# A change to a kernel

A Trainium2 kernel in raw Bass. Each change is traced through the code before it is run; then its result is given, and at the end why.

## The inputs

From the reference program:

~~~python
kernel_name = 'mk_gnn_preln_d2_gnn_r8_f8fe67'
~~~

The reference program's inputs, by name, type and shape:

~~~text
x: float32 [6250, 256]
src: int32 [100000]
dst: int32 [100000]
edge_type_2: int32 [100000]
L0_gnn_mask_embed: float32 [256]
L0_gnn_Wl: float32 [3, 256, 256]
L0_gnn_Wr: float32 [3, 256, 256]
L0_gnn_b: float32 [3, 256]
L0_gnn_gamma: float32 [3, 256]
L0_gnn_beta: float32 [3, 256]
L0_gnn_rmean: float32 [3, 256]
L0_gnn_rvar: float32 [3, 256]
L1_gnn_W_rel: float32 [2, 256, 256]
L1_gnn_b_rel: float32 [2, 256]
L1_gnn_W_ih: float32 [1024, 256]
L1_gnn_b_ih: float32 [1024]
L1_gnn_b_hh: float32 [1024]
L1_gnn_W1: float32 [128, 256]
L1_gnn_b1: float32 [128]
L1_gnn_W2: float32 [128, 128]
L1_gnn_b2: float32 [128]
L1_gnn_W3: float32 [256, 128]
L1_gnn_b3: float32 [256]
~~~

## The kernel

This version passes the check below. Parts that the changes do not touch are left out, as marked.

~~~python
from contextlib import ExitStack
from math import ceil, floor, sqrt
import concourse.bass as bass
from concourse import mybir
F32 = mybir.dt.float32
I32 = mybir.dt.int32
U8 = mybir.dt.uint8
ALU = mybir.AluOpType
ACT = mybir.ActivationFunctionType
AX = mybir.AxisListType
N, E, D = 6250, 100000, 256
P = 128
KD = D // P
TN = 125
TILES = N // TN
LAYERS = 3
EPS = 1e-5
W = D + 2
CHUNKS = -(-E // P)
BLOCKS = -(-CHUNKS // P)
CP = BLOCKS * P
FULL = E // (P * P)
LASTC = CHUNKS - 1 - FULL * P
LASTE = E - (CHUNKS - 1) * P
FAR = 16384.0
J = 18
SMAX = CHUNKS - J
R = 64
RPAD = 66
JP = 20
GRP = 2
XB = 5
STEPS = TILES // XB
PA = 112
FG = 16
FGROUPS = -(-CHUNKS // FG)
FROW0 = RPAD - FG
PER_TILE = E / P / TILES
SPREAD, SLACK = 0.05, 2.0
ROWS_EVERY, ROWS_FROM = 44, 70
ROW_CHUNKS = [*range(ROWS_FROM, CHUNKS, ROWS_EVERY), CHUNKS - 1]
NRC = len(ROW_CHUNKS)
OWN_ROWS = {1: (8, 24), 2: (12, 8, 12), 3: (12, 4, 8)}
OWN_SLOTS = {1: 4, 2: 2, 3: 2}
OWN_SEMS = 4
LOAD = 16
def own_last(L, m):
    return ((m + 1) * P - 1) // sum(OWN_ROWS[L])
def own_begin(L, m):
    return m * P // sum(OWN_ROWS[L])
def own_chunks(L):
    every = ceil(P / sum(OWN_ROWS[L]) * PER_TILE)
    for c0 in range(every, CHUNKS):
        cs = list(range(c0, CHUNKS - J - 12, every))
        if all(s_high(own_last(L, m) + 2) + J <= c and c not in ROW_CHUNKS for m, c in enumerate(cs)):
            break
    u = OWN_SLOTS[L]
    assert all(last_reader(cs[m - u]) <= own_begin(L, m) for m in range(u, len(cs)))
    return every, cs
ROW_SEMS = 8
LU = 4
assert TN * TILES == N and FGROUPS * FG <= CP and FROW0 * W >= TILES * W and LASTE < P
def s_low(t):
    return min(SMAX, max(0, ceil(PER_TILE * t - 0.5 - sqrt(SPREAD * t * (TILES - t) + SLACK) - 1e-3)))
def s_high(t):
    return min(SMAX, floor(PER_TILE * t - 0.5 + sqrt(SPREAD * t * (TILES - t) + SLACK) + 1e-3))
HEADS, LATES = 2, 2
HEAD = s_low(HEADS)
STORED = TILES - LATES
FROM = STORED * TN
LG = 3
LGROUPS = [range(c, min(c + LG, HEAD)) for c in range(0, HEAD, LG)]
LT0, LSTEP = 14, 2
NFIRST = 8
LAST_UNITS = TILES - 5
RELS = 8192.0
def late_group(t):
    return (t - LT0) // LSTEP if t >= LT0 and (t - LT0) % LSTEP == 0 and (t - LT0) // LSTEP < len(LGROUPS) else -1
def heads_of(c):
    return [t for t in range(HEADS) if s_low(t) <= c <= s_high(t) + J - 1]
TAIL0 = CHUNKS // GRP * GRP - (GRP if CHUNKS % GRP == 0 else 0)
GROUPS_OF = [list(range(c, c + GRP)) for c in range(0, TAIL0, GRP)]
GROUPS_OF += [list(range(c, min(c + 2, CHUNKS))) for c in range(TAIL0, CHUNKS, 2)]
MAIN = TAIL0 // GRP
NROWS = R // GRP + len(GROUPS_OF) - MAIN
GROUP_OF = {c: g for g, cs in enumerate(GROUPS_OF) for c in cs}
def shift(L):
    return R // 2 * (L % 2)
def rows_sem(L, c):
    g = GROUP_OF[c]
    return (g + shift(L) // GRP) % (R // GRP) if g < MAIN else R // GRP + g - MAIN
def gathered(L, cs):
    return 16 * len([c for c in cs if c not in by_rows(L)])
def rows_count(L, c):
    mine = rows_sem(L, c)
    return sum(gathered(i, cs) for i in range(L + 1) for g, cs in enumerate(GROUPS_OF)
               if rows_sem(i, cs[0]) == mine and (i, g) <= (L, GROUP_OF[c]))
def row_slot(m):
    return R + m % (RPAD - R)
def slot(L, c):
    return row_slot(ROW_CHUNKS.index(c)) if c in ROW_CHUNKS else (c + shift(L)) % R
def rows_in(m):
    return LASTE if ROW_CHUNKS[m] == CHUNKS - 1 else P
def own_count(L, m):
    return sum(16 * P for i in OWN_CHUNKS for r in range(len(OWN_CHUNKS[i]))
               if r % OWN_SEMS == m % OWN_SEMS and (i, r) <= (L, m))
def row_count(L, m):
    return sum(16 * rows_in(r) for i in range(L + 1) for r in range(NRC)
               if r % ROW_SEMS == m % ROW_SEMS and (i, r) <= (L, m))
UNITS = []
for c0 in range(0, CHUNKS, LU):
    UNITS.append((c0, [c for c in range(c0, min(c0 + LU, CHUNKS)) if c not in ROW_CHUNKS]))
    UNITS += [(c, [c]) for c in range(c0, min(c0 + LU, CHUNKS)) if c in ROW_CHUNKS]
def units_to(c):
    return max(u + 1 for u, (_, cs) in enumerate(UNITS) if min(cs) <= c)
def units_of(t):
    first, last = (units_to(min(s_high(i) + J - 1, CHUNKS - 1)) if i >= 0 else 0 for i in (t - 1, t))
    return range(first, last)
def last_reader(c):
    return max(t for t in range(TILES) if s_low(t) <= c)
OWN_EVERY = {i: own_chunks(i)[0] for i in OWN_ROWS}
OWN_CHUNKS = {i: own_chunks(i)[1] for i in OWN_ROWS}
def by_rows(L):
    return ROW_CHUNKS + OWN_CHUNKS.get(L, [])
def freed_by(L, c):
    if c >= R:
        return L * TILES + last_reader(c - R) + 1
    held = max(i for i in range(CHUNKS) if (i + shift(L - 1)) % R == (c + shift(L)) % R)
    return (L - 1) * TILES + last_reader(held) + 1
def gnn(nc, x, src, dst, rel, mask_embed, Wl, Wr, b, gamma, beta, rmean, rvar,
        WrelT, b_rel, WihT, b_ih, b_hh, W1T, b1, W2T, b2, W3T, b3, out):
    ctx = ExitStack()
    with ctx:
        ctx.enter_context(nc.allow_non_contiguous_dma(reason="bias columns and row ends: a few elements"))
        def sb(name, shape, dt=F32):
            return ctx.enter_context(nc.sbuf_tensor(name, shape, dt))
        def sem(name):
            return ctx.enter_context(nc.semaphore(name))
        H = [nc.dram_tensor(f"h{i}_dram", (N, D), F32, kind="Internal").ap() for i in range(LAYERS)]
        MSG = nc.dram_tensor("msg_dram", (2 * N, D), F32, kind="Internal").ap()
        msg_nrd = MSG.rearrange("(n r) d -> n r d", r=2)
        ident = sb("ident", [P, P])
        ones = sb("ones", [P, P])
        bound = sb("bound", [P, TILES + 1])
        eps_col = sb("eps_col", [P, 1])
        trow = sb("trow", [1, TILES])
        wl = sb("wl", [P, LAYERS, KD, D])
        wr = sb("wr", [P, LAYERS, KD, D])
        zrow = sb("zrow", [1, LAYERS * D])
        wrel = sb("wrel", [P, 2, KD, D])
        brelc = sb("brelc", [P, 2, KD])
        brelr = sb("brelr", [1, 2, D])
        wih = sb("wih", [P, KD, 4 * D])
        bihc = sb("bihc", [P, 2, 8])
        w1 = sb("w1", [P, KD, P])
        w2 = sb("w2", [P, P])
        w3 = sb("w3", [P, D])
        b12 = sb("b12", [P, 2])
        b3r = sb("b3r", [1, D])
        idx0 = sb("idx0", [P, CP], I32)
        idx1 = sb("idx1", [P, CP], I32)
        dstf = sb("dstf", [P, CP])
        poff = sb("poff", [32 * LAYERS + 1, TILES * JP], I32)
        srow = sb("srow", [1, TILES], I32)
        flags = sb("flags", [1, 1], I32)
        both = sb("both", [P, RPAD * W + 3840])
        ring = both[:, 0:RPAD * W]
        Hs = sb("Hs", [P, TILES * D])
        onehot = sb("onehot", [P, 2, J, TN])
        rdeg = sb("rdeg", [P, TILES])
        aggn = sb("aggn", [P, 2, D])
        xt = sb("xt", [P, 2, D])
        tT = sb("tT", [P, 2, 4, TN])
        stat = sb("stat", [P, 2, 12])
        idx_st = sb("idx_st", [P, FG], I32)
        idx_first = sb("idx_first", [P, NFIRST], I32)
        ust = sb("ust", [P, 2, LU, 6])
        umv = sb("umv", [P, 2, LU, 2])
        usc = sb("usc", [P, 2, 2, LU])
        sidx = sb("sidx", [32 * 3 + len(OWN_CHUNKS[3]), 2, P], I32)
        sidx_sp = sidx[0:NRC, :, :]
        sidx_own = {i: sidx[32 * i:32 * i + len(OWN_CHUNKS[i]), :, :] for i in OWN_CHUNKS}
        lns = sb("lns", [TN, XB, 6])
        lnm = sb("lnm", [TN, XB, 3])
        scr = both[:, RPAD * W:RPAD * W + 3840]
        def cut(at, n):
            return scr[:, at:at + n]
        hn = cut(0, D)
        tTh = cut(256, 2 * TN).rearrange("p (k n) -> p k n", k=2)
        y1 = cut(506, 4 * TN).rearrange("p (k n) -> p k n", k=4)
        msg = cut(1006, 4 * D).rearrange("p (q r d) -> p q r d", q=2, r=2)
        gate = cut(0, 6 * TN).rearrange("p (k n) -> p k n", k=6)
        cc = cut(750, 2 * TN).rearrange("p (k n) -> p k n", k=2)
        ct = cut(1000, 2 * TN).rearrange("p (k n) -> p k n", k=2)
        hid = cut(1250, 2 * TN).rearrange("p (k n) -> p k n", k=2)
        z12 = cut(1500, 2 * TN).rearrange("p (k n) -> p k n", k=2)
        ot = cut(1750, 2 * D).rearrange("p (q d) -> p q d", q=2)
        late_dst = cut(0, LG * HEADS * TN).rearrange("p (c h n) -> p c h n", h=HEADS, n=TN)
        late_src = cut(LG * HEADS * TN, 4 * LG * TN).rearrange("p (i c n) -> p i c n", i=4, n=TN)
        edge_row = [cut(2262 + HEAD * k, HEAD).bitcast(I32) for k in range(2)]
        own_at = {i: [(0 if i == 1 else 2320) + D * u for u in range(OWN_SLOTS[i])] for i in OWN_SLOTS}
        src_rel, is_late = cut(2400, HEAD), cut(2440, HEAD)
        late_of = cut(2840, 4 * HEADS * TN).rearrange("p (i h n) -> p i h n", i=4, h=HEADS)
        assert LG * (HEADS + 4) * TN <= 2300 and HEAD <= 40 and LATES * 2 == 4 and LATES <= STORED
        bn = wih[:, :, :].rearrange("p k n -> p (k n)")[:, 0:2 * LAYERS * D].rearrange("p (k d) -> p k d", k=2)
        bnrow = scr[0:1, 0:2 * LAYERS * D].rearrange("p (k d) -> p k d", k=2)
        maskb = xt[0:TN, 1, :]
        hot_flat = onehot[:, :, :, :].rearrange("p q j n -> p (q j n)")
        def edge_block(k, dt=None):
            a = hot_flat[:, k * CP:(k + 1) * CP]
            if dt is not None:
                a = a.bitcast(dt)
            return a.rearrange("p (j e) -> p j e", e=P)
        ei_dst, ei_src, ei_rel = (edge_block(k, I32) for k in range(3))
        ef_dst, ef_src = edge_block(3), edge_block(4)
        e_late = (STEPS - 2) * XB * D
        junk = Hs[:, e_late:e_late + BLOCKS * (P - 1)].rearrange("p (j e) -> p j e", e=P - 1)
        ef_msg = Hs[:, e_late + XB * D:e_late + XB * D + CP].rearrange("p (j e) -> p j e", e=P)
        before = cut(2 * CP, TILES * BLOCKS).rearrange("p (t j) -> p t j", j=BLOCKS)
        until = cut(2 * CP + 350, TILES * BLOCKS).rearrange("p (t j) -> p t j", j=BLOCKS)
        bad = cut(2 * CP + 700, 1)
        row = [scr[0:1, 2 * CP + 710 + 50 * k:2 * CP + 760 + 50 * k] for k in range(6)]
        fl = scr[0:1, 2 * CP + 1010:2 * CP + 1020]
        jrow = scr[0:1, 2 * CP + 1020:2 * CP + 1020 + 450]
        slot_of = wrel[0:32 * LAYERS + 1, :, :, :].rearrange("p r k n -> p (r k n)")[:, 0:CHUNKS].bitcast(I32)
        assert 2 * CP + 1470 <= 3840 and TILES * BLOCKS == 350
        ht = hot_flat[:, J * TN:J * TN + D]
        acc = ring
        ps = [ctx.enter_context(nc.psum_tensor(f"ps{q}", [P, 512], F32)) for q in range(2)]
        pA = ctx.enter_context(nc.psum_tensor("pA", [P, 512], F32))
        pB = ctx.enter_context(nc.psum_tensor("pB", [P, 512], F32))
        pC = ctx.enter_context(nc.psum_tensor("pC", [P, 512], F32))
        pD = ctx.enter_context(nc.psum_tensor("pD", [P, 512], F32))
        pE = ctx.enter_context(nc.psum_tensor("pE", [P, 512], F32))
        pI = ctx.enter_context(nc.psum_tensor("pI", [P, 512], F32))
# ... lines 236 to 256 left out
        N_EARLY, N_LATE = 16 * len(early_w), 16 * len(late_w)
        N_CONST = 6
# ... lines 259 to 353 left out
        def ready(eng, s, n):
            if n > 0:
                eng.wait_ge(s, n)
        def held(eng, s, n):
            eng.wait_ge(s, n)
            if not isinstance(n, int):
                eng.sem_inc(g_held, 1)
        def flag_of(eng):
            eng.wait_ge(s_tab, 1)
            return eng.value_load(flags[0:1, 0:1], min_val=0, max_val=1)
        def hs(t):
            return Hs[0:TN, bass.ds(t * D, D)]
        def stored(t):
            return s_st[t % 2] if t < STORED else s_end
        def all_stored(eng, L):
            for q in range(2):
                eng.wait_ge(s_st[q], 32 * L * STORED // 2)
            eng.wait_ge(s_end, 32 * LATES * L)
        def buffer_stored(eng, L, t):
            if t < 2:
                eng.wait_ge(s_end, 32 * LATES * L)
            else:
                eng.wait_ge(s_st[t % 2], 32 * (L * STORED // 2 + t // 2))
        def store_rows(eng, to, frm, t, landed):
            eng.dma_start(to[bass.ds(t * TN, PA)], frm[0:PA]).then_inc(landed, 16)
            eng.dma_start(to[bass.ds(t * TN + PA, TN - PA)], frm[PA:TN]).then_inc(landed, 16)
        def pe_turn(pe, L, k, q, h):
            pe.wait_ge(s_aggn, k + 1)
            for m in range(4 if L < LAYERS else 2):
                frm = aggn[0:TN, q, (m % 2) * P:(m % 2 + 1) * P] if m < 2 else h[:, (m % 2) * P:(m % 2 + 1) * P]
                i = pe.transpose(pA[:, m * TN:(m + 1) * TN], frm, ident[0:TN, 0:TN])
            i.then_inc(s_tr, 1)
        def pe_z(pe, L, k, q):
            pe.wait_ge(s_trc, k + 1)
            for m in range(4):
                w = (wl if m < 2 else wr)[:, L, m % 2, :]
                pe.matmul(pB[0:TN, 0:D], tT[:, q, m, :], w, start=(m == 0), stop=False)
            pe.matmul(pB[0:TN, 0:D], ones[0:1, 0:TN], zrow[0:1, L * D:(L + 1) * D],
                      start=False, stop=True).then_inc(s_z, 1)
        def pe_turn_h(pe, t):
            pe.wait_ge(s_hn, t + 1)
            for m in range(2):
                i = pe.transpose(pE[:, m * TN:(m + 1) * TN], hn[0:TN, m * P:(m + 1) * P], ident[0:TN, 0:TN])
            i.then_inc(s_trh, 1)
        def pe_y1(pe, t):
            pe.wait_ge(s_trhc, t + 1)
            for c in range(4):
                r, m = c // 2, c % 2
                for k in range(2):
                    i = pe.matmul(pC[:, c * TN:(c + 1) * TN], wrel[:, r, k, m * P:(m + 1) * P],
                                  tTh[:, k, :], start=(k == 0), stop=(k == 1))
            i.then_inc(s_y1, 1)
        def pe_y2(pe, t):
            pe.wait_ge(s_y1c, t + 1)
            for r in range(2):
                o = pD[0:TN, r * D:(r + 1) * D]
                for k in range(2):
                    pe.matmul(o, y1[:, 2 * r + k, :], wrel[:, r, k, :], start=(k == 0), stop=False)
                i = pe.matmul(o, ones[0:1, 0:TN], brelr[0:1, r, :], start=False, stop=True)
            i.then_inc(s_y2, 1)
        def pe_gates(pe, k, q):
            pe.wait_ge(s_trc, k + 1)
            for c, g in enumerate((0, 1, 4, 5, 6, 7)):
                o = pB[:, c * TN:(c + 1) * TN] if c < 4 else pC[:, (c - 4) * TN:(c - 3) * TN]
                for m in range(2):
                    i = pe.matmul(o, wih[:, m, g * P:(g + 1) * P], tT[:, q, m, :],
                                  start=(m == 0), stop=(m == 1))
                if c == 3:
                    i.then_inc(s_zin, 1)
            i.then_inc(s_z, 1)
        def pe_w1(pe, t):
            pe.wait_ge(s_hid, t + 1)
            for m in range(2):
                i = pe.matmul(pD[:, 0:TN], w1[:, m, :], hid[:, m, :], start=(m == 0), stop=(m == 1))
            i.then_inc(s_w1, 1)
        def pe_w2(pe, t):
            pe.wait_ge(s_w1c, t + 1)
            pe.matmul(pD[:, P:P + TN], w2[:, :], z12[:, 0, :], start=True, stop=True).then_inc(s_w2, 1)
        def pe_w3(pe, t):
            pe.matmul(pE[0:TN, 0:D], ones[0:1, 0:TN], b3r[0:1, :], start=True, stop=False)
            pe.wait_ge(s_w2c, t + 1)
            pe.matmul(pE[0:TN, 0:D], z12[:, 1, :], w3[:, :], start=False, stop=True).then_inc(s_w3, 1)
        def act_turned(a, L, k, q):
            a.wait_ge(s_tr, k + 1)
            n = 4 if L < LAYERS else 2
            a.copy(tT[:, q, 0:n, :], pA[:, 0:n * TN].rearrange("p (k n) -> p k n", k=n)).then_inc(s_trc, 1)
        def act_norm(a, t, q, h):
            a.wait_ge(s_var, t * 2 + 2)
            a.activation(stat[0:TN, q, 8:9], stat[0:TN, q, 7:8], ACT.Sqrt, bias=eps_col[0:TN, :])\
                .then_inc(s_sd, 1)
            a.wait_ge(s_nrm, t * 2 + 2)
            a.activation(hn[0:TN, :], h, ACT.Relu, bias=stat[0:TN, q, 10:11], scale=stat[0:TN, q, 9:10])\
                .then_inc(s_hn, 1)
        def act_turned_h(a, t):
            a.wait_ge(s_trh, t + 1)
            a.copy(tTh[:, :, :], pE[:, 0:2 * TN].rearrange("p (k n) -> p k n", k=2)).then_inc(s_trhc, 1)
        def act_y1(a, t):
            a.wait_ge(s_y1, t + 1)
            for c in range(4):
                i = a.activation(y1[:, c, :], pC[:, c * TN:(c + 1) * TN], ACT.Relu,
                                 bias=brelc[:, c // 2, c % 2:c % 2 + 1])
            i.then_inc(s_y1c, 1)
        def act_y2(a, t, q):
            a.wait_ge(s_y2, t + 1)
            a.activation(msg[0:TN, q, :, :], pD[0:TN, :].rearrange("p (r d) -> p r d", r=2), ACT.Relu)\
                .then_inc(s_y2c, 1)
        def act_gates(a, k, t):
            a.wait_ge(s_zin, t + 1)
            for c, (g, f) in enumerate(((0, ACT.Sigmoid), (1, ACT.Sigmoid), (4, ACT.Tanh),
                                        (5, ACT.Tanh), (6, ACT.Sigmoid), (7, ACT.Sigmoid))):
                p = pB[:, c * TN:(c + 1) * TN] if c < 4 else pC[:, (c - 4) * TN:(c - 3) * TN]
                if c == 4:
                    a.wait_ge(s_z, k + 1)
                i = a.activation(gate[:, c, :], p, f, bias=bihc[:, 0, g:g + 1])
            i.then_inc(s_gatec, 1)
            a.wait_ge(s_cell, t + 1)
            a.activation(ct[:, :, :], cc[:, :, :], ACT.Tanh).then_inc(s_cellt, 1)
        def act_w1(a, t):
            a.wait_ge(s_w1, t + 1)
            a.activation(z12[:, 0, :], pD[:, 0:TN], ACT.Relu, bias=b12[:, 0:1]).then_inc(s_w1c, 1)
        def act_w2(a, t):
            a.wait_ge(s_w2, t + 1)
            a.activation(z12[:, 1, :], pD[:, P:P + TN], ACT.Relu, bias=b12[:, 1:2]).then_inc(s_w2c, 1)
        def dve_degree(v, t, count):
            inv = rdeg[0:TN, bass.ds(t, 1)]
            v.tensor_scalar(inv, count, 1.0, None, ALU.max).then_inc(s_deg, 1)
            held(v, s_deg, t * 2 + 1)
            v.reciprocal(inv, inv).then_inc(s_deg, 1)
            v.wait_ge(s_deg, t * 2 + 2)
        def dve_aggn(v, L, t, q, total):
            inv = rdeg[0:TN, bass.ds(t, 1)]
            if L < LAYERS:
                v.tensor_scalar(aggn[0:TN, q, :], total, inv, None, ALU.mult).then_inc(s_aggn, 1)
            else:
                v.tensor_copy(aggn[0:TN, q, :], total).then_inc(s_aggn, 1)
        def dve_new(v, k, t):
            v.wait_ge(s_z, k + 1)
            v.scalar_tensor_tensor(hs(t), pB[0:TN, 0:D], 0.0, hs(t), ALU.max, ALU.add).then_inc(s_new, 1)
        def dve_x1(v, k, t, q, qx):
            v.wait_ge(s_z, k + 1)
            v.tensor_tensor(pB[0:TN, 0:D], pB[0:TN, 0:D], xt[0:TN, qx, :], ALU.add).then_inc(s_add, 1)
            v.wait_ge(s_add, t + 1)
            v.tensor_tensor(hs(t), pB[0:TN, 0:D], hs(t), ALU.add).then_inc(s_new, 1)
            held(v, s_new, k + 1)
            v.bn_stats(stat[0:TN, q, 0:6], hs(t)).then_inc(s_var, 1)
            held(v, s_var, t * 2 + 1)
            v.bn_aggr(stat[0:TN, q, 6:8], stat[0:TN, q, 0:6]).then_inc(s_var, 1)
        def dve_norm(v, t, q):
            held(v, s_sd, t + 1)
            v.reciprocal(stat[0:TN, q, 9:10], stat[0:TN, q, 8:9]).then_inc(s_nrm, 1)
            v.wait_ge(s_nrm, t * 2 + 1)
            v.scalar_tensor_tensor(stat[0:TN, q, 10:11], stat[0:TN, q, 6:7], -1.0, stat[0:TN, q, 9:10],
                                   ALU.mult, ALU.mult).then_inc(s_nrm, 1)
        def dve_cells(v, t):
            v.wait_ge(s_gatec, t + 1)
            v.tensor_tensor(cc[:, :, :], gate[:, 0:2, :], gate[:, 2:4, :], ALU.mult).then_inc(s_cell, 1)
        def dve_hidden(v, t):
            v.wait_ge(s_cellt, t + 1)
            v.tensor_tensor(hid[:, :, :], gate[:, 4:6, :], ct[:, :, :], ALU.mult).then_inc(s_hid, 1)
        def dve_out(v, t, q):
            v.wait_ge(s_w3, t + 1)
            v.tensor_tensor(ot[0:TN, q, :], pE[0:TN, 0:D], hs(t), ALU.add).then_inc(s_new, 1)
# ... lines 516 to 520 left out
            def load_x(q):
                for p0, p1 in ((0, PA), (PA, TN)):
                    sp.dma_start(hsv[p0:p1, q * XB:(q + 1) * XB, :], xv[q, p0:p1, :, :]).then_inc(s_x[q], 16)
# ... lines 524 to 590 left out
            def iota(ap, pattern, base, cm):
                g.iota(ap, pattern=pattern, base=base, channel_multiplier=cm,
                       allow_small_or_imprecise_dtypes=True).then_inc(s_const, 1)
# ... lines 594 to 599 left out
            def gather(L, c, table, idx):
                at = slot(L, c) * W
                g.indirect_dma_start(ring[:, at:at + D], None, table,
                                     bass.IndirectOffsetOnAxis(idx[:, c:c + 1], 0))\
                    .then_inc(s_rows[rows_sem(L, c)], 16)
# ... lines 605 to 651 left out
        def _(a):
            def edges(ei, of, landed):
                a.dma_start(ei[:, 0:FULL, :], of[0:FULL * P * P].rearrange("(j p e) -> p j e", p=P, e=P))\
                    .then_inc(landed, 16)
            def edge_ends(ei, of, landed):
                a.dma_start(ei[0:LASTC, FULL, :], of[FULL * P * P:(CHUNKS - 1) * P]
                            .rearrange("(p e) -> p e", e=P)).then_inc(landed, 16)
                a.dma_start(ei[LASTC:LASTC + 1, FULL, 0:LASTE], of[(CHUNKS - 1) * P:E]
                            .rearrange("(a e) -> a e", a=1)).then_inc(landed, 16)
            tables = ((ei_src, src, s_e_src), (ei_dst, dst, s_e_dst), (ei_rel, rel, s_e_rel))
            for table in tables:
                edges(*table)
            a.wait_ge(s_pad, 3)
            for table in tables:
                edge_ends(*table)
            for k, of in enumerate((src, rel)):
                e0 = (ROWS_FROM + 1 - ROWS_EVERY) * P
                a.dma_start(sidx_sp[NRC - 1:NRC, k, :], of[E - P:E].rearrange("(a e) -> a e", a=1))\
                    .then_inc(s_sidx_in, 16)
                a.dma_start(sidx_sp[0:NRC - 1, k, :], of[e0:e0 + (NRC - 1) * ROWS_EVERY * P]
                            .rearrange("(m c e) -> m c e", c=ROWS_EVERY, e=P)[:, ROWS_EVERY - 1, :])\
                    .then_inc(s_sidx_in, 16)
                for i, cs in OWN_CHUNKS.items():
                    e0 = (cs[0] + 1 - OWN_EVERY[i]) * P
                    if k == 0 or i == LAYERS:
                        a.dma_start(sidx_own[i][:, k, :], of[e0:e0 + len(cs) * OWN_EVERY[i] * P]
                                    .rearrange("(m c e) -> m c e", c=OWN_EVERY[i], e=P)[:, OWN_EVERY[i] - 1, :])\
                            .then_inc(s_sidx_in, 16)
            a.wait_ge(s_e_src, 48)
            a.copy(ef_src, ei_src).then_inc(s_f_src, 1)
            for turned, frm, to, done in ((s_t_src, (pA, pB), idx0, s_idx0), (s_t_msg, (pC, pD), idx1, s_idx1)):
                a.wait_ge(turned, 1)
                a.copy(to[:, 0:512], frm[0][:, 0:512]).then_inc(done, 1)
                a.copy(to[:, 512:CP], frm[1][:, 0:CP - 512]).then_inc(done, 1)
            a.wait_ge(s_const, N_CONST + 2)
            def norm_rows(q):
                a.wait_ge(s_lnstat, q + 1)
                a.activation(lnm[:, :, 2:3], lnm[:, :, 1:2], ACT.Sqrt, bias=eps_col[0:TN, :]).then_inc(s_lnsq, 1)
                a.wait_ge(s_lnr, q + 1)
                for i in range(XB):
                    t = q * XB + i
                    done = a.activation(hs(t), hs(t), ACT.Relu, bias=lnm[:, i, 0:1], scale=lnm[:, i, 2:3])
                done.then_inc(s_lnh, 1)
            def fold_root():
                a.wait_ge(s_early, N_EARLY)
                a.activation(pC[:, 0:512], bn[:, 0, 0:512], ACT.Sqrt, bias=eps_col[:, :]).then_inc(s_bnsq, 1)
                a.activation(pD[:, 0:256], bn[:, 0, 512:768], ACT.Sqrt, bias=eps_col[:, :]).then_inc(s_bnsq, 1)
            def unit_root(u):
                a.wait_ge(s_uv, u + 1)
                ready(a, s_lnc, u - 1)
                a.activation(usc[:, u % 2, 0, :], umv[:, u % 2, :, 1], ACT.Sqrt, bias=eps_col[:, :]).then_inc(s_usq, 1)
            def unit_rows(u):
                c0, cs = UNITS[u]
                a.wait_ge(s_ur, u + 1)
                for c in cs:
                    rows = ring[:, slot(0, c) * W:slot(0, c) * W + D]
                    i = a.activation(rows, rows, ACT.Relu, bias=usc[:, u % 2, 1, c - c0:c - c0 + 1],
                                     scale=usc[:, u % 2, 0, c - c0:c - c0 + 1])
                i.then_inc(s_lnc, 1)
            def units(us):
                for u in us:
                    if u == us[0]:
                        unit_root(u)
                    if u + 1 in us:
                        unit_root(u + 1)
                    unit_rows(u)
            def own_rows(L, t, place):
                if L not in OWN_CHUNKS:
                    return
                nodes, table = (N, (x, H[1], H[2])[L]) if L < LAYERS else (2 * N, MSG)
                flat = table.rearrange("(a n) d -> a (n d)", a=1).bitcast(U8)
                at = t * sum(OWN_ROWS[L]) + sum(OWN_ROWS[L][:place])
                end = min(at + OWN_ROWS[L][place], P * len(OWN_CHUNKS[L]))
                if t == 0 and place == 0:
                    all_stored(a, L)
                while at < end:
                    m, p0 = at // P, at % P
                    n = min(end - at, P - p0, LOAD)
                    at += n
                    at0 = own_at[L][m % OWN_SLOTS[L]]
                    if p0 == 0 and m >= OWN_SLOTS[L]:
                        a.wait_ge(s_agg, L * TILES + last_reader(OWN_CHUNKS[L][m - OWN_SLOTS[L]]) + 1)
                    _, rows = nc.values_load_multi_w_load_instructions(
                        sidx_own[L][m:m + 1, L // LAYERS, p0:p0 + n], engines=(mybir.EngineType.Activation,),
                        min_val=0, max_val=(nodes - 1) * 4 * D,
                        skip_runtime_bounds_check_because="the indices of the edges' sources")
                    for e in range(n):
                        a.dma_start(scr[p0 + e:p0 + e + 1, at0:at0 + D].bitcast(U8),
                                    flat[:, bass.ds(rows[e], 4 * D)]).then_inc(s_own[m % OWN_SEMS], 16)
            general = flag_of(a)
            a.wait_ge(s_sidx, 5)
            with a.If(general == 0):
                norm_rows(0)
                units(units_of(0)[:3])
                fold_root()
                units(units_of(0)[3:])
                units(units_of(1))
                for L in range(LAYERS + 1):
                    if L == LAYERS - 1:
                        a.wait_ge(s_late, N_LATE)
                    if L == LAYERS:
                        a.wait_ge(s_bih, 1)
                    for t in range(TILES):
                        k = L * TILES + t
                        q = k % 2
                        if L == 1 and t == 1:
                            a.wait_ge(s_off, TILES)
                            for to, frm in late_w:
                                a.dma_start(to, frm).then_inc(s_late, 16)
                        if L == LAYERS - 2 and t == TILES - 2:
                            for u in range(2):
                                a.dma_start(xt[0:TN, u, :], x[u * TN:(u + 1) * TN, :]).then_inc(s_xt[u], 16)
                        ready(a, s_z, k - 1)
                        act_turned(a, L, k, q)
                        own_rows(L, t, 0)
                        if L == 0 and t + 1 < STEPS:
                            norm_rows(t + 1)
                        if L == 0 and late_group(t - 2 * LSTEP) == len(LGROUPS) - 1:
                            a.wait_ge(s_lmm, len(LGROUPS))
                            for i, p in ((0, pC), (2, pD)):
                                a.copy(late_of[0:TN, i:i + 2, :, :].rearrange("p i h n -> p (i h n)"),
                                       p[0:TN, 0:2 * HEADS * TN]).then_inc(s_lof, 1)
                        if L == 0 and t >= LAST_UNITS:
                            a.wait_ge(s_new, k + 1)
                            store_rows(a, H[1], Hs[:, t * D:(t + 1) * D], t, stored(t))
                        if L == 0 and t + 2 < TILES:
                            units(units_of(t + 2))
                        if L == LAYERS - 1:
                            ready(a, s_trh, t)
                            act_norm(a, t, q, hs(t))
                            ready(a, s_y1, t)
                            act_turned_h(a, t)
                            own_rows(L, t, 1)
                            ready(a, s_y2, t)
                            act_y1(a, t)
                            own_rows(L, t, 2)
                            if t + 2 < TILES:
                                a.wait_ge(s_add, t + 1)
                                a.dma_start(xt[0:TN, t % 2, :], x[(t + 2) * TN:(t + 3) * TN, :])\
                                    .then_inc(s_xt[t % 2], 16)
                            if t >= 2:
                                buffer_stored(a, L, t)
                            act_y2(a, t, q)
                            a.wait_ge(s_y2c, t + 1)
                            store_rows(a, msg_nrd, msg[:, q, :, :], t, stored(t))
                        elif L == 0 and t >= LAST_UNITS:
                            continue
                        elif L < LAYERS:
                            a.wait_ge(s_new, k + 1)
                            store_rows(a, H[L + 1], Hs[:, t * D:(t + 1) * D], t, stored(t))
                            own_rows(L, t, 1)
                        else:
                            ready(a, s_hid, t)
                            if t == 0:
                                a.wait_ge(s_end, 32 * LATES * LAYERS)
                            act_gates(a, k, t)
                            ready(a, s_w2, t)
                            act_w1(a, t)
                            ready(a, s_w3, t)
                            act_w2(a, t)
                            own_rows(L, t, 1)
                            a.wait_ge(s_new, k + 1)
                            store_rows(a, out, ot[:, q, :], t, stored(t))
                            own_rows(L, t, 2)
            with a.If(general > 0):
                for q in range(STEPS):
                    norm_rows(q)
                fold_root()
                a.wait_ge(s_fold, 1)
                for to, frm in late_w:
                    a.dma_start(to, frm).then_inc(s_late, 16)
                for L in range(LAYERS + 1):
                    if L == LAYERS - 1:
                        a.wait_ge(s_late, N_LATE)
                    if L == LAYERS:
                        a.wait_ge(s_bih, 1)
                        a.wait_ge(s_idx1, 2)
                    idx = idx0 if L < LAYERS else idx1
                    with a.Fori(0, FGROUPS) as i:
                        a.wait_ge(g_grp, i + (L * FGROUPS + 1))
                        a.copy(idx_st[:, :], idx[:, bass.ds(i * FG, FG)]).then_inc(g_idx, 1)
                    with a.Fori(0, TILES) as t:
                        k = t + L * TILES
                        a.wait_ge(g_done, k + 1)
                        act_turned(a, L, k, 0)
                        if L == LAYERS - 1:
                            act_norm(a, t, 0, hs(t))
                            act_turned_h(a, t)
                            act_y1(a, t)
                            act_y2(a, t, 0)
                        if L == LAYERS:
                            act_gates(a, k, t)
                            act_w1(a, t)
                            act_w2(a, t)
        @block.vector
        def _(v):
            dv = 0
            def step(i):
                nonlocal dv
                i.then_inc(s_dv, 1)
                dv += 1
            def own():
                v.wait_ge(s_dv, dv)
            v.wait_ge(s_e_dst, 48)
            v.tensor_copy(ef_dst, ei_dst).then_inc(s_f_dst, 1)
            v.wait_ge(s_e_src, 48)
            v.wait_ge(s_e_rel, 48)
            v.scalar_tensor_tensor(ef_msg, ei_src, 2.0, ei_rel, ALU.mult, ALU.add).then_inc(s_f_msg, 1)
            v.wait_ge(s_f_dst, 1)
            v.scalar_tensor_tensor(junk, ef_dst[:, :, 0:P - 1], 1.0, ef_dst[:, :, 1:P], ALU.mult, ALU.is_gt,
                                   accum_out=bad).then_inc(s_cnt, 1)
            v.wait_ge(s_const, N_CONST + 2)
            v.tensor_tensor(before, ef_dst[:, :, P - 1:P].rearrange("p j a -> p a j")
                            .to_broadcast([P, TILES, BLOCKS]),
                            bound[:, 0:TILES].unsqueeze(2).to_broadcast([P, TILES, BLOCKS]), ALU.is_lt)\
                .then_inc(s_cnt, 1)
            v.tensor_tensor(until, ef_dst[:, :, 0:1].rearrange("p j a -> p a j").to_broadcast([P, TILES, BLOCKS]),
                            bound[:, 1:TILES + 1].unsqueeze(2).to_broadcast([P, TILES, BLOCKS]), ALU.is_lt)\
                .then_inc(s_cnt, 1)
            def norm_rows(q):
                v.wait_ge(s_x[q], 32)
                ready(v, s_lnh, q)
                for i in range(XB):
                    step(v.bn_stats(lns[:, i, :], hs(q * XB + i)))
                own()
                for i in range(XB):
                    last = v.bn_aggr(lnm[:, i, 0:2], lns[:, i, :])
                last.then_inc(s_lnstat, 1)
                v.wait_ge(s_lnsq, q + 1)
                step(v.reciprocal(lnm[:, :, 2:3], lnm[:, :, 2:3]))
                own()
                v.scalar_tensor_tensor(lnm[:, :, 0:1], lnm[:, :, 0:1], -1.0, lnm[:, :, 2:3],
                                       ALU.mult, ALU.mult).then_inc(s_lnr, 1)
            v.wait_ge(s_t_dst, 1)
            v.tensor_copy(dstf[:, 0:512], ps[0][:, 0:512]).then_inc(s_dstf, 1)
            v.tensor_copy(dstf[:, 512:CP], ps[1][:, 0:CP - 512]).then_inc(s_dstf, 1)
            first_of, last_of, span, far_off, drift, limit = row
# ... lines 889 to 958 left out
            with v.If(general == 0):
                def hot(k):
                    t = k % TILES
                    ready(v, s_agg, k - 1)
                    s = v.value_load(srow[0:1, t:t + 1], min_val=0, max_val=SMAX)
                    if k < TILES:
                        v.tensor_copy(poff[:, t * JP:t * JP + J], slot_of[:, bass.ds(s, J)]).then_inc(s_off, 1)
                    v.scalar_tensor_tensor(
                        onehot[:, k % 2, :, :],
                        dstf[:, bass.ds(s, J)].unsqueeze(2).to_broadcast([P, J, TN]), bound[:, t:t + 1],
                        pI[:, 0:TN].unsqueeze(1).to_broadcast([P, J, TN]),
                        ALU.subtract, ALU.is_equal).then_inc(s_hot, 1)
                un = 0
                slots = ring[:, :].rearrange("p (r w) -> p r w", w=W)
                def unit_stats(u):
                    nonlocal un
                    c0, cs = UNITS[u]
                    for c in cs:
                        if c in ROW_CHUNKS:
                            m = ROW_CHUNKS.index(c)
                            v.wait_ge(s_row[m % ROW_SEMS], row_count(0, m))
                        else:
                            v.wait_ge(s_rows[rows_sem(0, c)], rows_count(0, c))
                        v.bn_stats(ust[:, u % 2, c - c0, :], ring[:, slot(0, c) * W:slot(0, c) * W + D]).then_inc(s_un, 1)
                        un += 1
                    v.wait_ge(s_un, un)
                    for c in cs:
                        i = v.bn_aggr(umv[:, u % 2, c - c0, :], ust[:, u % 2, c - c0, :])
                    i.then_inc(s_uv, 1)
                def unit_scales(u):
                    nonlocal un
                    c0, cs = UNITS[u]
                    n = len(cs) if cs[0] in ROW_CHUNKS else min(LU, CHUNKS - c0)
                    root, shift = usc[:, u % 2, 0, 0:n], usc[:, u % 2, 1, 0:n]
                    marks = slots[:, slot(0, cs[0]) if n == 1 else c0 % R:, D + 1][:, 0:n]
                    v.tensor_scalar(marks, idx0[:, c0:c0 + n], 0, None, ALU.is_equal).then_inc(s_un, 1)
                    un += 1
                    v.wait_ge(s_usq, u + 1)
                    ready(v, s_lnc, u - 1)
                    v.reciprocal(root, root).then_inc(s_un, 1)
                    v.wait_ge(s_un, un + 1)
                    v.scalar_tensor_tensor(root, idx0[:, c0:c0 + n], 0.0, root, ALU.is_gt, ALU.mult).then_inc(s_un, 1)
                    v.wait_ge(s_un, un + 2)
                    v.scalar_tensor_tensor(shift, umv[:, u % 2, 0:n, 0], -1.0, root, ALU.mult, ALU.mult)\
                        .then_inc(s_ur, 1)
                    un += 2
                def units(us):
                    for u in us:
                        if u == us[0]:
                            unit_stats(u)
                        if u + 1 in us:
                            unit_stats(u + 1)
                        unit_scales(u)
                lv = 0
                def late_step(i):
                    nonlocal lv
                    i.then_inc(s_lv, 1)
                    lv += 1
                def late_begin():
                    late_step(v.memset(pC[:, 0:2 * HEADS * TN], 0.0))
                    late_step(v.memset(pD[:, 0:2 * HEADS * TN], 0.0))
                    late_step(v.scalar_tensor_tensor(src_rel, idx0[:, 0:HEAD], -2.0, idx1[:, 0:HEAD], ALU.mult, ALU.add))
                    late_step(v.tensor_scalar(is_late, idx0[:, 0:HEAD], FROM, None, ALU.is_ge))
                    v.wait_ge(s_lv, lv)
                    late_step(v.scalar_tensor_tensor(src_rel, src_rel, RELS, idx0[:, 0:HEAD], ALU.mult, ALU.add))
                    v.wait_ge(s_lv, lv)
                def late_ends(g):
                    cs = LGROUPS[g]
                    n = len(cs)
                    c0, c1 = cs[0], cs[-1] + 1
                    iota = pI[:, 0:TN].unsqueeze(1).to_broadcast([P, n, TN])
                    for h in sorted({h for c in cs for h in heads_of(c)}):
                        late_step(v.scalar_tensor_tensor(
                            late_dst[:, 0:n, h, :], dstf[:, c0:c1].unsqueeze(2).to_broadcast([P, n, TN]),
                            float(h * TN), iota, ALU.subtract, ALU.is_equal))
                    for i in range(4):
                        late_step(v.scalar_tensor_tensor(
                            late_src[:, i, 0:n, :], src_rel[:, c0:c1].unsqueeze(2).to_broadcast([P, n, TN]),
                            FROM + i // 2 * TN + RELS * (i % 2), iota, ALU.subtract, ALU.is_equal))
                    v.wait_ge(s_lv, lv)
                    v.sem_inc(s_lin, 1)
                def late_rows():
                    for k, idx in enumerate((idx0, idx1)):
                        v.scalar_tensor_tensor(edge_row[k], is_late, -float((k + 1) * LATES * TN), idx[:, 0:HEAD],
                                               ALU.mult, ALU.add).then_inc(s_lidx, 1)
                    late_step(v.scalar_tensor_tensor(dstf[:, 0:HEAD], is_late, FAR, dstf[:, 0:HEAD],
                                                     ALU.mult, ALU.add))
                    v.wait_ge(s_lv, lv)
                v.memset(umv[:, :, :, :], 1.0).then_inc(s_un, 1)
                un += 1
                v.wait_ge(s_un, un)
                v.wait_ge(s_t_src, 1)
                v.wait_ge(s_t_msg, 1)
                norm_rows(0)
                hot(0)
                hot(1)
                units(units_of(0)[:3])
                fold()
                units(units_of(0)[3:])
                units(units_of(1))
                for L in range(LAYERS + 1):
                    if L == LAYERS - 1:
                        v.wait_ge(s_late, N_LATE)
                        v.tensor_tensor(bihc[:, 0, :], bihc[:, 0, :], bihc[:, 1, :], ALU.add).then_inc(s_bih, 1)
                    for t in range(TILES):
                        k = L * TILES + t
                        q = k % 2
                        v.wait_ge(s_agg, k + 1)
                        ready(v, s_tr, k - 1)
                        if L == 0:
                            dve_degree(v, t, ps[q][0:TN, D:D + 1])
                            v.tensor_copy(stat[0:TN, q, 0:1], ps[q][0:TN, D + 1:W]).then_inc(s_cnt0, 1)
                            v.wait_ge(s_cnt0, t * 2 + 1)
                            v.scalar_tensor_tensor(ps[q][0:TN, 0:D], maskb, stat[0:TN, q, 0:1], ps[q][0:TN, 0:D],
                                                   ALU.mult, ALU.add).then_inc(s_cnt0, 1)
                            v.wait_ge(s_cnt0, t * 2 + 2)
                        dve_aggn(v, L, t, q, ps[q][0:TN, 0:D])
                        if k + 2 < (LAYERS + 1) * TILES:
                            hot(k + 2)
                        if L == 0 and t + 1 < STEPS:
                            norm_rows(t + 1)
                        if L == 0 and t >= LAST_UNITS:
                            dve_new(v, k, t)
                        if L == 0 and t + 2 < TILES:
                            units(units_of(t + 2))
                        if L == 0 and t >= LAST_UNITS:
                            continue
                        if L < LAYERS - 1:
                            dve_new(v, k, t)
                            if L == 0 and t == LT0 - 1:
                                late_begin()
                            if L == 0 and late_group(t) >= 0:
                                ready(v, s_lmm, late_group(t))
                                late_ends(late_group(t))
                            if L == 0 and late_group(t - LSTEP) == len(LGROUPS) - 1:
                                late_rows()
                        elif L == LAYERS - 1:
                            v.wait_ge(s_xt[t % 2], 16 * (t // 2 + 1))
                            dve_x1(v, k, t, q, t % 2)
                            ready(v, s_hn, t - 1)
                            dve_norm(v, t, q)
                        else:
                            dve_cells(v, t)
                            ready(v, s_w1, t)
                            dve_hidden(v, t)
                            buffer_stored(v, L, t)
                            dve_out(v, t, q)
            with v.If(general > 0):
                dv = dv_setup
                for c in range(R):
                    if c not in ROW_CHUNKS:
                        v.wait_ge(s_rows[rows_sem(0, c)], rows_count(0, c))
                for q in range(STEPS):
                    norm_rows(q)
                fold()
                v.sem_inc(g_grp, 1)
                v.sem_inc(g_acc, 1)
                v.wait_ge(s_t_src, 1)
                v.wait_ge(s_t_msg, 1)
                v.wait_ge(s_const, N_CONST + 2)
                for L in range(LAYERS + 1):
                    if L == LAYERS - 1:
                        v.wait_ge(s_late, N_LATE)
                        v.tensor_tensor(bihc[:, 0, :], bihc[:, 0, :], bihc[:, 1, :], ALU.add).then_inc(s_bih, 1)
                    v.memset(acc[0:TN, 0:TILES * W], 0.0).then_inc(g_zero, 1)
                    v.wait_ge(g_zero, L + 1)
                    with v.Fori(0, FGROUPS) as i:
                        with v.Fori(0, TILES) as t:
                            m = i * TILES + t + L * FGROUPS * TILES
                            v.wait_ge(g_sum, m + 1)
                            v.scalar_tensor_tensor(
                                onehot[:, 0, 0:FG, :],
                                dstf[:, bass.ds(i * FG, FG)].unsqueeze(2).to_broadcast([P, FG, TN]),
                                bound[:, bass.ds(t, 1)],
                                pI[:, 0:TN].unsqueeze(1).to_broadcast([P, FG, TN]),
                                ALU.subtract, ALU.is_equal).then_inc(g_hot, 1)
                            v.wait_ge(g_sum, m + 2)
                            v.wait_ge(g_acc, m + 1)
                            total = acc[0:TN, bass.ds(t * W, W)]
                            v.tensor_tensor(total, ps[0][0:TN, 0:W], total, ALU.add).then_inc(g_acc, 1)
                        v.wait_ge(g_acc, i * TILES + (L * FGROUPS * TILES + TILES + 1))
                        v.sem_inc(g_grp, 1)
                    with v.Fori(0, TILES) as t:
                        k = t + L * TILES
                        v.wait_ge(g_done, k + 1)
                        v.tensor_copy(ht[0:TN, :], hs(t)).then_inc(g_ht, 1)
                        if L == 0:
                            dve_degree(v, t, acc[0:TN, bass.ds(t * W + D, 1)])
                        dve_aggn(v, L, t, 0, acc[0:TN, bass.ds(t * W, D)])
                        if L < LAYERS - 1:
                            dve_new(v, k, t)
                        elif L == LAYERS - 1:
                            v.wait_ge(g_xt, t * 16 + 16)
                            dve_x1(v, k, t, 0, 0)
                            dve_norm(v, t, 0)
                        else:
                            dve_cells(v, t)
                            dve_hidden(v, t)
                            dve_out(v, t, 0)
        @block.tensor
        def _(pe):
            pe.wait_ge(s_const, N_CONST + 2)
            def turn(ef, to):
                for j in range(BLOCKS):
                    i = pe.transpose(to[j // 4][:, (j % 4) * P:(j % 4 + 1) * P], ef[:, j, :], ident[:, :])
                return i
            pe.wait_ge(s_f_dst, 1)
            turn(ef_dst, ps).then_inc(s_t_dst, 1)
            pe.wait_ge(s_f_src, 1)
            turn(ef_src, (pA, pB)).then_inc(s_t_src, 1)
            pe.wait_ge(s_f_msg, 1)
            turn(ef_msg, (pC, pD)).then_inc(s_t_msg, 1)
            pe.wait_ge(s_cnt, 3)
            pe.matmul(pE[0:1, 0:TILES * BLOCKS], ones[:, 0:1], before.rearrange("p t j -> p (t j)"),
                      start=True, stop=True)
            pe.matmul(pI[0:1, 0:TILES * BLOCKS], ones[:, 0:1], until.rearrange("p t j -> p (t j)"),
                      start=True, stop=True)
            pe.matmul(pE[0:1, 400:401], ones[:, 0:1], bad, start=True, stop=True).then_inc(s_cnts, 1)
            pe.wait_ge(s_dstf, 2)
            pe.matmul(ps[0][0:1, 0:448], ident[:, P - 1:P], dstf[:, 0:448], start=True, stop=True)
            pe.matmul(ps[1][0:1, 0:448], ident[:, P - 1:P], dstf[:, 448:CP], start=True, stop=True)\
                .then_inc(s_last, 1)
            general = flag_of(pe)
            pe.wait_ge(s_idx0, 2)
            pe.wait_ge(s_idx1, 2)
            with pe.If(general == 0):
                def stages(L, t):
                    k = L * TILES + t
                    q = k % 2
                    def turn_rows():
                        ready(pe, s_trc, k)
                        pe_turn(pe, L, k, q, Hs[0:TN, t * D:(t + 1) * D])
                    def z():
                        ready(pe, s_new, k)
                        pe_z(pe, L, k, q)
                    def turn_h():
                        ready(pe, s_trhc, t)
                        pe_turn_h(pe, t)
                    def hidden1():
                        ready(pe, s_y1c, t)
                        pe_y1(pe, t)
                    def hidden2():
                        ready(pe, s_y2c, t)
                        pe_y2(pe, t)
                    def gates():
                        ready(pe, s_gatec, t)
                        pe.wait_ge(s_new, LAYERS * TILES)
                        pe_gates(pe, k, q)
                    def mlp1():
                        ready(pe, s_w2c, t)
                        pe_w1(pe, t)
                    def mlp3():
                        pe.wait_ge(s_new, k)
                        pe_w3(pe, t)
# ... lines 1213 to 1217 left out
                def late_counts(g):
                    pe.wait_ge(s_lin, g + 1)
                    for c in LGROUPS[g]:
                        hs_of = heads_of(c)
                        h0, h1 = hs_of[0], hs_of[-1] + 1
                        for i in range(4):
                            o = (pC, pD)[i // 2]
                            at = (i % 2) * HEADS * TN
                            mm = pe.matmul(o[0:TN, at + h0 * TN:at + h1 * TN], late_src[:, i, c - LGROUPS[g][0], :],
                                           late_dst[:, c - LGROUPS[g][0], h0:h1, :].rearrange("p h n -> p (h n)"),
                                           start=False, stop=False, skip_group_check=True)
                    mm.then_inc(s_lmm, 1)
# ... lines 1230 to 1327 left out
_NAMES = ["x", "src", "dst", "edge_type_2", "L0_gnn_mask_embed", "L0_gnn_Wl", "L0_gnn_Wr", "L0_gnn_b",
# ... lines 1329 to 1331 left out
_TURNED = ("L1_gnn_W_rel", "L1_gnn_W_ih", "L1_gnn_W1", "L1_gnn_W2", "L1_gnn_W3")
def kernel(**inputs):
# ... lines 1334 to 1339 left out
    for name in _NAMES:
# ... lines 1341 to 1345 left out
        args.append(nc.dram_tensor(f"in_{name}_dram", a.shape, _mybir.dt.from_np(a.dtype),
                                   kind="ExternalInput").ap())
    args.append(nc.dram_tensor("out_0_dram", (N, D), _mybir.dt.float32, kind="ExternalOutput").ap())
# ... lines 1349 to 1352 left out
~~~

## The check

Each version is built for the chip and then run in the instruction-level simulator with its race detector on. The run must end, and the outputs must be finite and agree with the reference within bounds. A version can fail by a data race, a semaphore race, a deadlock, NaN or inf, wrong values, a read of memory that it has not written, or a refusal by the build. The simulator fills memory that was never written with NaN and refuses most reads of bytes that still belong to an earlier tile. The race detector takes semaphore waits and drains, with what follows from them, as order. Queue order serves between TensorE's matmuls and transposes, except in the row-tile case below; on another engine it does not order a compute instruction's write after an earlier compute instruction's read, whatever the distance. It also counts as data races, when nothing orders them, two engines on one PSUM bank and 32-partition quadrant, reads included; two matmuls from different row tiles of one tiling mode into one bank and quadrant; and two Pool instructions in which different Q7 cores both read or both write the same 16 partitions, the cores being counted from each operand's start partition. A wait on an engine's compute instruction covers its earlier compute instructions. Most reads of SBUF or PSUM bytes last written under another tensor's name are refused, padding included.

## Change 1, to the kernel above

~~~diff
--- before.py
+++ after.py
@@ -73,6 +73,7 @@
 LT0, LSTEP = 14, 2
 NFIRST = 8
 LAST_UNITS = TILES - 5
+EARLY_UNITS = 3
 RELS = 8192.0
 def late_group(t):
     return (t - LT0) // LSTEP if t >= LT0 and (t - LT0) % LSTEP == 0 and (t - LT0) // LSTEP < len(LGROUPS) else -1
@@ -113,6 +114,8 @@
     UNITS += [(c, [c]) for c in range(c0, min(c0 + LU, CHUNKS)) if c in ROW_CHUNKS]
 def units_to(c):
     return max(u + 1 for u, (_, cs) in enumerate(UNITS) if min(cs) <= c)
+def units_at(t):
+    return units_of(t + 2)[:EARLY_UNITS] if t == TILES - 4 else units_of(t + 2)
 def units_of(t):
     first, last = (units_to(min(s_high(i) + J - 1, CHUNKS - 1)) if i >= 0 else 0 for i in (t - 1, t))
     return range(first, last)
@@ -764,6 +767,8 @@
                         ready(a, s_z, k - 1)
                         act_turned(a, L, k, q)
                         own_rows(L, t, 0)
+                        if L == 0 and t == TILES - 3:
+                            units(units_of(t + 1)[EARLY_UNITS:])
                         if L == 0 and t + 1 < STEPS:
                             norm_rows(t + 1)
                         if L == 0 and late_group(t - 2 * LSTEP) == len(LGROUPS) - 1:
@@ -775,7 +780,7 @@
                             a.wait_ge(s_new, k + 1)
                             store_rows(a, H[1], Hs[:, t * D:(t + 1) * D], t, stored(t))
                         if L == 0 and t + 2 < TILES:
-                            units(units_of(t + 2))
+                            units(units_at(t))
                         if L == LAYERS - 1:
                             ready(a, s_trh, t)
                             act_norm(a, t, q, hs(t))
@@ -1073,6 +1078,8 @@
                                                    ALU.mult, ALU.add).then_inc(s_cnt0, 1)
                             v.wait_ge(s_cnt0, t * 2 + 2)
                         dve_aggn(v, L, t, q, ps[q][0:TN, 0:D])
+                        if L == 0 and t == TILES - 3:
+                            units(units_of(t + 1)[EARLY_UNITS:])
                         if k + 2 < (LAYERS + 1) * TILES:
                             hot(k + 2)
                         if L == 0 and t + 1 < STEPS:
@@ -1080,7 +1087,7 @@
                         if L == 0 and t >= LAST_UNITS:
                             dve_new(v, k, t)
                         if L == 0 and t + 2 < TILES:
-                            units(units_of(t + 2))
+                            units(units_at(t))
                         if L == 0 and t >= LAST_UNITS:
                             continue
                         if L < LAYERS - 1:
~~~

### Trace

1. The diff, hunk by hunk.
 - `EARLY_UNITS = 3` is a new constant.
 - `units_at(t)` returns `units_of(48)[:3]` when t is 46, and otherwise `units_of(t + 2)`.
 - ScalarE at L=0, t=47 runs `units(units_of(48)[3:])` after `act_turned` and `own_rows`. It touches `usc`, `umv`, ring rows, `s_usq` and `s_lnc`.
 - The later ScalarE call uses `units_at(t)`.
 - VectorE at t=47 runs the same slice after `dve_aggn` and before `hot(49)`. It touches `ust`, `umv`, `usc`, the ring marks, `s_un`, `s_uv` and `s_ur`.
 - The later VectorE call uses `units_at(t)`.

2. Which units move? PER_TILE is 15.625, CHUNKS is 782 and SMAX is 764. `s_high(47)` = floor(733.875 + 3.008 + 0.001) = 736, so its last chunk is 753. `s_high(48)` = floor(749.5 + 2.608 + 0.001) = 752, so its last chunk is 769. Row chunks are 70, 114, ..., 730, 774 and 781. `units_of(48)` therefore holds the blocks at 756, 760, 764 and 768. The first three stay at t=46, and block 768 (chunks 768 to 771) moves to t=47. `units_of(49)` holds 772 (without 774), 774, 776, 780 and 781, and still runs at t=47. No unit is lost or doubled, and the order is unchanged.

3. Does slicing break `units`? A range slice is a range, so `u == us[0]` and `u + 1 in us` both work. For a single unit both engines run its first stage and then its last. With u the index of 768, VectorE does stats, scales; ScalarE does root, rows. `un` increments remain paired with waits in program order. At t=0, 45 and 46 the inserted branch is false; at 47 it is true; at 48 and 49 it is false and no trailing units follow.

4. Do the two-deep buffers stay ordered? `ust[:, u % 2]` was read by bn_aggr of u-2. The scales of u-1 wait for a later VectorE increment, `v.wait_ge(s_un, un + 2)`, which covers it. ScalarE's read of `umv` for u-2 is covered by `s_usq` in its scales. The `usc` writes wait through `ready(v, s_lnc, u - 1)` and `ready(a, s_lnc, u - 1)`. The split puts scales(u-1) before stats(u), so these orders hold.

5. Are the ring rows free and landed? Chunk 768 uses slot 0, held before by 704. `s_low(45)` is 699 and `s_low(46)` is 715, so the last reader is tile 45 and `freed_by` gives 46. For 771, held by 707, it is also 46. VectorE at t=47 has passed `s_agg >= 48`, and `unit_stats` waits on `s_rows` for the data. The marks go to slots 0 to 3, also freed.

6. Can VectorE and ScalarE block each other at t=47? VectorE's scales need `s_usq`, which ScalarE gives only after `act_turned(47)`. That needs `s_tr >= 48`, so TensorE must have run `turn_rows` for tile 47. `turn_rows` needs `s_aggn >= 48`, issued just before the inserted VectorE call, and `s_trc >= 47`, from the previous turn. `dve_new(46)` ran at t=46, so TensorE's z for 47 is not held. `hot(49)` comes later but is not needed by turn 47. These two engines make no cycle alone.

7. Can TensorE close a cycle? Tile 48's aggregation reads block 768 only after `s_lnc` covers it. If TensorE waits for all of tile 48's units before the first product and turns tile 47 inside that aggregation, the cycle is: `s_lnc` needs ScalarE past turn 47, and turn 47 needs TensorE past `s_lnc`. The loop ordering these waits is left out, so the cycle can be neither shown nor excluded. With a wait per product, `s_high(48) + j` reaches 768 only at j=16. The first sixteen products then need only the three early units, and turn 47 can fit among them. The split at three matches that bound.

8. Does an access lose its cover elsewhere? ScalarE stores tile 47 after `s_new >= 48`, still followed by `units_of(49)`. Row-chunk units 774 and 781 are unmoved. `norm_rows` is inactive, as STEPS is 10. The general branch calls none of this. No new operand form appears, so engine legality is unchanged.

9. Forecast: values, buffers and printed semaphores hold. The riskiest new dependence is block 768 behind `act_turned(47)`. `pe.wait_ge(s_aggn, k + 1)` is met before the inserted VectorE work, and the j=16 bound leaves room for the turn. A deadlock is the remaining risk, resting on the omitted TensorE wait placement. A pass is the likelier result.

Verdict before the run: it passes the check (chance of passing: 66 in 100).

### Result

The version passed the check.

## Why change 1 passed

A near version deadlocked:

~~~text
DeadlockException: Deadlock detected!
simulate(): machine quiescent with 6 timeline(s) still parked — deadlock:
  The program has branches, so an instruction said to be still to come may never run.
  Core 0: PE is stuck at I-100553 (FusedRegOps, just before kernel.py:1283): s_lnc (Sem167) is 209 and must be >= 210. Everything found on this core that adds to it has run; ACT I-38981 (Activation, kernel.py:713) is the last in program order.
[cut]
~~~

From that version to this one:

~~~diff
--- before.py
+++ after.py
@@ -116,7 +116,5 @@
     return max(u + 1 for u, (_, cs) in enumerate(UNITS) if min(cs) <= c)
 def units_at(t):
-    if t == TILES - 4:
-        return units_of(t + 2)[:EARLY_UNITS]
-    return units_of(TILES - 2)[EARLY_UNITS:] if t == TILES - 3 else units_of(t + 2)
+    return units_of(t + 2)[:EARLY_UNITS] if t == TILES - 4 else units_of(t + 2)
 def units_of(t):
     first, last = (units_to(min(s_high(i) + J - 1, CHUNKS - 1)) if i >= 0 else 0 for i in (t - 1, t))
@@ -771,5 +769,5 @@
                         own_rows(L, t, 0)
                         if L == 0 and t == TILES - 3:
-                            units(units_at(t))
+                            units(units_of(t + 1)[EARLY_UNITS:])
                         if L == 0 and t + 1 < STEPS:
                             norm_rows(t + 1)
@@ -782,5 +780,5 @@
                             a.wait_ge(s_new, k + 1)
                             store_rows(a, H[1], Hs[:, t * D:(t + 1) * D], t, stored(t))
-                        if L == 0 and t + 2 < TILES and t != TILES - 3:
+                        if L == 0 and t + 2 < TILES:
                             units(units_at(t))
                         if L == LAYERS - 1:
@@ -1082,5 +1080,5 @@
                         dve_aggn(v, L, t, q, ps[q][0:TN, 0:D])
                         if L == 0 and t == TILES - 3:
-                            units(units_at(t))
+                            units(units_of(t + 1)[EARLY_UNITS:])
                         if k + 2 < (LAYERS + 1) * TILES:
                             hot(k + 2)
@@ -1089,5 +1087,5 @@
                         if L == 0 and t >= LAST_UNITS:
                             dve_new(v, k, t)
-                        if L == 0 and t + 2 < TILES and t != TILES - 3:
+                        if L == 0 and t + 2 < TILES:
                             units(units_at(t))
                         if L == 0 and t >= LAST_UNITS:
~~~

The change could most easily have broken in the tail of the unit list. At t=47 two slices are due: block 768, held back from tile 48's units, and all of `units_of(49)`: 772, 774, 776, 780 and 781. In the passing version `if L == 0 and t + 2 < TILES:` with `units(units_at(t))` still runs at t=47 on ScalarE and VectorE. There `units_at` falls through to `units_of(t + 2)`, so the second slice is issued.

The near version added `and t != TILES - 3` on both engines. Its `units_at(47)` returned only `units_of(TILES - 2)[EARLY_UNITS:]`, so those five units were never issued. `UNITS` has 196 blocks plus 18 row chunks, 214 in all, and `unit_rows` adds one to `s_lnc` for each. 214 - 5 = 209 is the value in the message, and TensorE needed 210, the unit of block 772. Both engines dropped the same units, at the tail of the list, so only a consumer could notice. The message says everything found on this core that adds to `s_lnc` had run.

The deciding rule comes from the code and the message: a semaphore wait needs its increments issued. Moving block 768 behind `act_turned` at t=47 also holds, because `dve_aggn` comes before the inserted VectorE call. The TensorE side of that order is in lines left out, and the pass shows that it does not block.

On a chip. No chip run of this version is shown, and a pass in the simulator leaves that open.

The trace in hindsight. Step 2 decided it: it lists the four units of tile 48 and the five of tile 49, and finds that none is lost or doubled. That is the fact the near version breaks. Recounted: `s_high(47)` 736, `s_high(48)` 752, last chunks 753 and 769, and chunk 704's last reader tile 45 all stand. Step 7 rested on left-out TensorE lines. Its account of a wait per product, with j=16 as the bound, is a guess that fits. The pass settles its deadlock doubt in the simulator, though not how the waits are placed.

To carry over. When a slice of statically listed work is moved between loop trips on two engines, list the units each trip issues and check that the total equals the full list (here 214), since a loss made equally on both engines at the tail of the list shows only at the consumer's wait.
